# A change to a kernel

A Trainium2 kernel in Tile for eight cores. Each change is traced through the code before it is run; then its result is given, and at the end why.

## The inputs

From the reference program:

~~~python
kernel_name = 'mk_flamingo_gated_d1_seqx_r4_e060ec'
~~~

The reference program's inputs, by name, type and shape, before any split over the cores:

~~~text
x: bfloat16 [32, 128, 512]
ctx_512: bfloat16 [32, 128, 128]
g_xattn: bfloat16 [1]
g_ffn: bfloat16 [1]
L0_ffn_Wg1: bfloat16 [8, 512]
L0_ffn_Wg2: bfloat16 [8, 8]
L0_ffn_Wup: bfloat16 [8, 256, 512]
L0_ffn_bup: bfloat16 [8, 256]
L0_ffn_Wdown: bfloat16 [8, 512, 256]
L0_ffn_bdown: bfloat16 [8, 512]
~~~

## The kernel

This version passes the check below.

~~~python
import concourse.tile as tile
from concourse import bass, mybir
from concourse.masks import make_identity
BF = mybir.dt.bfloat16
F32 = mybir.dt.float32
AF = mybir.ActivationFunctionType
ALU = mybir.AluOpType
AX = mybir.AxisListType
CORES = ("core_a", "core_b", "hbm")
GROUPS = [list(range(8))]
def input_shard_spec():
    return {
        "x": (CORES, None, None),
        "ctx_512": (CORES, None, None),
        "L0_ffn_Wup": (CORES, None, None),
        "L0_ffn_Wdown": (CORES, None, None),
    }
def kernel(tc, ins, outs):
    nc = tc.nc
    x, ctx = ins["x"], ins["ctx_512"]
    out = outs[0]
    NB = 4
    with (
        tc.sbuf_pool(name="const", bufs=1) as cp,
        tc.sbuf_pool(name="work", bufs=2) as wp,
        tc.psum_pool(name="ps", bufs=1) as pp,
    ):
        def ps(shape, dt, tag, bufs):
            return pp.tile(shape, dt, name=tag, tag=tag, bufs=bufs)
        xt = [cp.tile([128, 512], BF, name=f"xt{b}") for b in range(NB)]
        ct = cp.tile([128, NB, 128], BF, name="ct")
        wu = cp.tile([128, 2, 512], BF, name="wu")
        wd = cp.tile([128, 4, 256], BF, name="wd")
        nc.sync.dma_start(out=xt[0][:], in_=x[0])
        nc.scalar.dma_start(out=ct[:], in_=ctx.rearrange("b s d -> s b d"))
        nc.sync.dma_start(out=xt[1][:], in_=x[1])
        nc.scalar.dma_start(out=wu[:], in_=ins["L0_ffn_Wup"][0].rearrange("(c p) d -> p c d", p=128))
        nc.sync.dma_start(out=wd[:], in_=ins["L0_ffn_Wdown"][0].rearrange("(c p) h -> p c h", p=128))
        nc.sync.dma_start(out=xt[2][:], in_=x[2])
        nc.sync.dma_start(out=xt[3][:], in_=x[3])
        bup_r = cp.tile([16, 128], BF, name="bup_r")
        wg1_r = cp.tile([8, 512], BF, name="wg1_r")
        wg2_r = cp.tile([8, 8], BF, name="wg2_r")
        bdn = cp.tile([8, 512], BF, name="bdn")
        gx = cp.tile([128, 2], BF, name="gx")
        nc.sync.dma_start(out=gx[:, 0:1], in_=ins["g_xattn"][:].partition_broadcast(128))
        nc.sync.dma_start(out=gx[:, 1:2], in_=ins["g_ffn"][:].partition_broadcast(128))
        nc.sync.dma_start(out=bup_r[:], in_=ins["L0_ffn_bup"].rearrange("e (c p) -> (e c) p", p=128))
        nc.sync.dma_start(out=wg1_r[:], in_=ins["L0_ffn_Wg1"][:, :])
        nc.sync.dma_start(out=wg2_r[:], in_=ins["L0_ffn_Wg2"][:, :])
        nc.sync.dma_start(out=bdn[:], in_=ins["L0_ffn_bdown"][:, :])
        mh = cp.tile([128, 1], F32, name="mh")
        nc.gpsimd.memset(mh[:], -0.5)
        ident = cp.tile([128, 128], BF, name="ident")
        make_identity(nc, ident[:])
        ctm = cp.tile([128, NB, 2, 128], BF, name="ctm")
        nc.vector.memset(ctm[:], 0.0)
        vx = cp.tile([128, NB, 8, 17], BF, name="vx")
        nc.vector.memset(vx[:], 1.0)
        c5 = ct[:].rearrange("p b (r i d) -> p b r i d", r=4, i=2)
        m5 = ctm[:].rearrange("p b j (r i d) -> p b j r i d", r=4, i=2)
        for i in range(2):
            nc.gpsimd.tensor_copy(m5[:, :, i, :, i, :], c5[:, :, :, i, :])
        tg = cp.tile([128, 2], F32, name="tg")
        sel = cp.tile([8, 8, 128], BF, name="sel")
        k8 = cp.tile([128, NB, 8], F32, name="k8")
        x2 = [cp.tile([128, 512], BF, name=f"x2{b}") for b in range(NB)]
        xT = [cp.tile([128, 4, 256], BF, name=f"xT{h}") for h in range(2)]
        eu = cp.tile([128, 8, 1024], BF, name="eu")
        ed = cp.tile([128, 8, 1024], BF, name="ed")
        mu = cp.tile([128, 1024], BF, name="mu")
        md = cp.tile([128, 1024], BF, name="md")
        ev = [cp.tile([128, 8, 512], BF, name=f"ev{i}") for i in range(NB)]
        ym = [cp.tile([128, 512], BF, name=f"ym{i}") for i in range(NB)]
        bup = cp.tile([128, 16], F32, name="bup")
        buph = cp.tile([128, 16], F32, name="buph")
        wg1 = cp.tile([128, 32], BF, name="wg1")
        wg2 = cp.tile([8, 8], BF, name="wg2")
        kp = cp.tile([128, NB, 2, 128], BF, name="kp")
        qT = [cp.tile([128, 512], BF, name=f"qT{b}") for b in range(NB)]
        def stats(src):
            st = wp.tile([128, 6], F32, name="st")
            mv = wp.tile([128, 2], F32, name="mv")
            ve = wp.tile([128, 1], F32, name="ve")
            rs = wp.tile([128, 1], F32, name="rs")
            nc.vector.bn_stats(st[:], src)
            nc.vector.bn_aggr(mv[:], st[:])
            nc.vector.tensor_scalar(ve[:], mv[:, 1:2], 1e-5, None, ALU.add)
            nc.gpsimd.tensor_tensor(rs[:], ve[:], mh[:], ALU.pow)
            return mv, rs
        def query(b):
            mv, rs = stats(xt[b][:])
            xn = wp.tile([128, 512], BF, name="xn")
            src = xt[b][:].rearrange("p (k g d) -> p k g d", g=4, d=16)
            dst = xn[:].rearrange("p (g k d) -> p k g d", g=4, d=16)
            if b == 0:
                nc.vector.tensor_scalar(dst, src, mv[:, 0:1], rs[:], ALU.subtract, ALU.mult)
            else:
                nc.gpsimd.tensor_scalar(dst, src, mv[:, 0:1], rs[:], ALU.subtract, ALU.mult)
            pq = ps([128, 512], BF, "m", 2)
            for g in range(4):
                nc.tensor.transpose(pq[:, g * 128:(g + 1) * 128], xn[:, g * 128:(g + 1) * 128], ident[:])
            nc.vector.tensor_copy(qT[b][:], pq[:])
        def scores(b):
            pT = wp.tile([128, 8, 512], BF, name="pT")
            for i in range(2):
                for r in range(4):
                    sp = ps([128, 512], F32, "s", 4)
                    nc.tensor.matmul(sp[:], lhsT=kp[32 * r:32 * r + 32, b, i, :], rhs=qT[b][32 * r:32 * r + 32, :], start=True, stop=True)
                    nc.scalar.activation(pT[:, 2 * r + i, :], sp[:], AF.Exp, scale=0.25)
            return pT
        def attend(b, pT):
            t = wp.tile([128, 512], BF, name="t")
            for hf in range(2):
                po = ps([128, 16, 17], F32, "o", 2)
                for i in range(2):
                    for rr in range(2):
                        kk = 2 * rr + i
                        kv = hf * 4 + kk
                        for g in range(4):
                            nc.tensor.matmul(po[:, kk * 4 + g, :], lhsT=pT[:, kv, g * 128:(g + 1) * 128], rhs=vx[:, b, kv, :], start=True, stop=True)
                rc = wp.tile([128, 16], F32, name="rc")
                nc.vector.reciprocal(rc[:], po[:, :, 16])
                nc.vector.scalar_tensor_tensor(
                    t[:, hf * 256:(hf + 1) * 256].rearrange("p (h d) -> p h d", d=16),
                    po[:, :, 0:16], tg[:, 0:1], rc[:].unsqueeze(2).to_broadcast([128, 16, 16]), ALU.mult, ALU.mult)
            nc.vector.tensor_add(x2[b][:], t[:], xt[b][:])
        def norm2(b):
            mv, rs = stats(x2[b][:])
            xm = wp.tile([128, 512], BF, name="xm")
            nc.vector.tensor_scalar(xm[:], x2[b][:], mv[:, 0:1], rs[:], ALU.subtract, ALU.mult)
            pq = ps([128, 512], BF, "m", 2)
            for dc in range(4):
                nc.tensor.transpose(pq[:, dc * 128:(dc + 1) * 128], xm[:, dc * 128:(dc + 1) * 128], ident[:])
            o = (b % 2) * 128
            nc.vector.tensor_copy(xT[b // 2][:, :, o:o + 128], pq[:].rearrange("p (c t) -> p c t", c=4))
        def gate(h):
            pz = ps([8, 256], F32, "m", 2)
            for dc in range(4):
                nc.tensor.matmul(pz[:], lhsT=wg1[:, dc * 8:dc * 8 + 8], rhs=xT[h][:, dc, :], start=dc == 0, stop=dc == 3)
            th = wp.tile([8, 256], BF, name="th")
            nc.scalar.activation(th[:], pz[:], AF.Tanh)
            pl = ps([128, 2, 8], F32, "m", 2)
            for j in range(2):
                nc.tensor.matmul(pl[:, j, :], lhsT=th[:, j * 128:(j + 1) * 128], rhs=wg2[:], start=True, stop=True)
            lg = wp.tile([128, 2, 8], F32, name="lg")
            nc.vector.tensor_copy(lg[:], pl[:])
            t8 = wp.tile([128, 2, 8], F32, name="t8")
            lr = wp.tile([128, 2, 8], F32, name="lr")
            mm = wp.tile([128, 2], F32, name="mm")
            for j in range(2):
                nc.vector.max(t8[:, j, :], lg[:, j, :])
            kk = k8[:, 2 * h:2 * h + 2, :]
            nc.vector.tensor_copy(kk[:, :, 0:2], t8[:, :, 0:2])
            nc.vector.tensor_tensor(mm[:], t8[:, :, 0], t8[:, :, 1], ALU.add)
            for j in range(2):
                nc.vector.match_replace(lr[:, j, :], kk[:, j, :], lg[:, j, :], -3.0e38)
            nc.vector.scalar_tensor_tensor(lg[:], mm[:].unsqueeze(2).to_broadcast([128, 2, 8]), -0.5, lg[:], ALU.mult, ALU.add)
            nc.scalar.activation(t8[:], lg[:], AF.Tanh)
            nc.vector.tensor_scalar(lr[:], lr[:], -1.0e38, 0.5, ALU.is_lt, ALU.mult)
            sc = wp.tile([128, 2, 8], BF, name="sc")
            nc.vector.scalar_tensor_tensor(sc[:], t8[:], 1.0, lr[:], ALU.add, ALU.mult)
            pc = ps([8, 256], BF, "m", 2)
            for j in range(2):
                nc.tensor.transpose(pc[:, j * 128:(j + 1) * 128], sc[:, j, :], ident[:])
            scT = wp.tile([8, 256], BF, name="scT")
            nc.vector.tensor_copy(scT[:], pc[:])
            bc = wp.tile([128, 8, 256], BF, name="bc")
            for e2 in range(4):
                pb = ps([128, 2, 256], F32, "m", 2)
                for j in range(2):
                    nc.tensor.matmul(pb[:, j, :], lhsT=sel[:, 2 * e2 + j, :], rhs=scT[:], start=True, stop=True)
                nc.scalar.activation(bc[:, 2 * e2:2 * e2 + 2, :], pb[:], AF.Copy, scale=0.5)
            return scT, bc
        def up(h, bc):
            h2 = wp.tile([128, 16, 256], BF, name="h2")
            for e in range(8):
                pu = ps([128, 2, 256], F32, "s", 4)
                for hc in range(2):
                    for dc in range(4):
                        nc.tensor.matmul(pu[:, hc, :], lhsT=wuT[:, e, dc, hc * 128:(hc + 1) * 128], rhs=xT[h][:, dc, :], start=dc == 0, stop=dc == 3)
                w = wp.tile([128, 2, 256], BF, name="w", bufs=4)
                th = wp.tile([128, 2, 256], F32, name="tu", bufs=4)
                for hc in range(2):
                    k = 2 * e + hc
                    nc.scalar.activation(th[:, hc, :], pu[:, hc, :], AF.Tanh, bias=buph[:, k:k + 1], scale=0.5)
                bce = bc[:, e, :].unsqueeze(1).to_broadcast([128, 2, 256])
                nc.gpsimd.tensor_tensor(th[:], th[:], bce, ALU.mult)
                nc.gpsimd.tensor_tensor(w[:], th[:], bce, ALU.add)
                for hc in range(2):
                    k = 2 * e + hc
                    nc.vector.scalar_tensor_tensor(h2[:, k, :], pu[:, hc, :], bup[:, k:k + 1], w[:, hc, :], ALU.add, ALU.mult)
            return h2
        outv = out.rearrange("(r b) s d -> b s r d", b=NB)
        def down(b, scT, h2, cc):
            o = (b % 2) * 128
            pd = ps([128, 512], F32, "o", 2)
            nc.tensor.matmul(pd[:], lhsT=scT[:, o:o + 128], rhs=bdn[:], start=True, stop=False)
            for eh in range(16):
                nc.tensor.matmul(pd[:], lhsT=h2[:, eh, o:o + 128], rhs=wdT[:, eh // 2, eh % 2, :], start=False, stop=eh == 15)
            nc.vector.scalar_tensor_tensor(ym[b][:], pd[:], tg[:, 1:2], x2[b][:], ALU.mult, ALU.add)
            cc.remote_dma_broadcast_einops(ev[b][:], ym[b][:], remote_sem=cc.sems[2 + b], repeat="R p f -> S p R f")
            cc.wait_inc(cc.sems[2 + b], 16, acquire=[ev[b][:]])
            nc.sync.dma_start(out=outv[b], in_=ev[b][:])
        with tc.collective(
            replica_groups=GROUPS, shared_outs=[eu[:], ed[:]] + [e[:] for e in ev], sems=6
        ) as cc:
            query(0)
            pt = ps([128, 1024], BF, "m", 2)
            for j in range(8):
                nc.tensor.transpose(pt[:, j * 128:(j + 1) * 128], ctm[:, j // 2, j % 2, :], ident[:])
            nc.scalar.copy(kp[:].rearrange("p b i t -> p (b i t)"), pt[:])
            pt = ps([128, 4, 2, 128], BF, "o", 2)
            for dc in range(4):
                for hc in range(2):
                    nc.tensor.transpose(pt[:, dc, hc, :], wu[:, hc, dc * 128:(dc + 1) * 128], ident[:])
            nc.vector.tensor_copy(mu[:], pt[:].rearrange("p a b c -> p (a b c)"))
            cc.remote_dma_broadcast_einops(eu[:], mu[:], remote_sem=cc.sems[0], repeat="R p f -> S p R f")
            cc.wait_inc(cc.sems[0], 16, acquire=[eu[:]])
            pt = ps([128, 2, 4, 128], BF, "o", 2)
            for hc in range(2):
                for oc in range(4):
                    nc.tensor.transpose(pt[:, hc, oc, :], wd[:, oc, hc * 128:(hc + 1) * 128], ident[:])
            nc.vector.tensor_copy(md[:], pt[:].rearrange("p a b c -> p (a b c)"))
            cc.remote_dma_broadcast_einops(ed[:], md[:], remote_sem=cc.sems[1], repeat="R p f -> S p R f")
            cc.wait_inc(cc.sems[1], 16, acquire=[ed[:]])
            wuT = eu[:].rearrange("p e (c h) -> p e c h", c=4)
            wdT = ed[:].rearrange("p e (c o) -> p e c o", c=2)
            nc.gpsimd.tensor_copy(vx[:, :, :, 0:16], ct[:].rearrange("p b (k d) -> p b k d", d=16))
            p0 = scores(0)
            query(1)
            p1 = scores(1)
            nc.scalar.activation(tg[:], gx[:], AF.Tanh)
            attend(0, p0)
            query(2)
            norm2(0)
            pt = ps([128, 1024], BF, "m", 2)
            nc.tensor.transpose(pt[:, 0:16], bup_r[:], ident[0:16, 0:16])
            for dc in range(4):
                nc.tensor.transpose(pt[:, 16 + dc * 8:24 + dc * 8], wg1_r[:, dc * 128:(dc + 1) * 128], ident[0:8, 0:8])
            nc.tensor.transpose(pt[0:8, 48:56], wg2_r[:], ident[0:8, 0:8])
            nc.vector.tensor_copy(bup[:], pt[:, 0:16])
            nc.vector.tensor_copy(wg1[:], pt[:, 16:48])
            nc.vector.tensor_copy(wg2[:], pt[0:8, 48:56])
            nc.gpsimd.tensor_scalar(buph[:], bup[:], 0.5, None, ALU.mult)
            nc.gpsimd.tensor_copy(sel[:], ident[0:8, 0:8].unsqueeze(2).to_broadcast([8, 8, 128]))
            nc.gpsimd.memset(k8[:], 3.0e38)
            p2 = scores(2)
            attend(1, p1)
            norm2(1)
            query(3)
            g0 = gate(0)
            p3 = scores(3)
            attend(2, p2)
            norm2(2)
            h2a = up(0, g0[1])
            attend(3, p3)
            norm2(3)
            g1 = gate(1)
            down(0, g0[0], h2a, cc)
            down(1, g0[0], h2a, cc)
            h2b = up(1, g1[1])
            down(2, g1[0], h2b, cc)
            down(3, g1[0], h2b, cc)
~~~

## The check

Each version is built for the chip and then run in the instruction-level simulator with its race detector on. The run must end, and the outputs must be finite and agree with the reference within bounds. A version can fail by a data race, a semaphore race, a deadlock, NaN or inf, wrong values, a read of memory that it has not written, or a refusal by the build. The simulator fills memory that was never written with NaN and refuses most reads of bytes that still belong to an earlier tile. Tile gives a tile its slot at its first write; tiles of one tag take their slots in the order in which the code first writes them, while other ready work may be reordered; a deadlock over slots is found when the kernel is built.

## Change 1, to the kernel above

~~~diff
--- before.py
+++ after.py
@@ -8,6 +8,7 @@
 AX = mybir.AxisListType
 CORES = ("core_a", "core_b", "hbm")
 GROUPS = [list(range(8))]
+LO, HI = 1.0e-18, 1.0e18
 def input_shard_spec():
     return {
         "x": (CORES, None, None),
@@ -53,19 +54,21 @@
         nc.gpsimd.memset(mh[:], -0.5)
         ident = cp.tile([128, 128], BF, name="ident")
         make_identity(nc, ident[:])
-        ctm = cp.tile([128, NB, 2, 128], BF, name="ctm")
-        nc.vector.memset(ctm[:], 0.0)
+        ones = cp.tile([128, 1], F32, name="ones")
+        mask = cp.tile([128, 8], F32, name="mask")
         vx = cp.tile([128, NB, 8, 17], BF, name="vx")
-        nc.vector.memset(vx[:], 1.0)
-        c5 = ct[:].rearrange("p b (r i d) -> p b r i d", r=4, i=2)
-        m5 = ctm[:].rearrange("p b j (r i d) -> p b j r i d", r=4, i=2)
-        for i in range(2):
-            nc.gpsimd.tensor_copy(m5[:, :, i, :, i, :], c5[:, :, :, i, :])
         tg = cp.tile([128, 2], F32, name="tg")
         sel = cp.tile([8, 8, 128], BF, name="sel")
         k8 = cp.tile([128, NB, 8], F32, name="k8")
+        kTs = cp.tile([128, NB * 128], BF, name="kTs")
+        kp = cp.tile([128, 8, NB, 128], BF, name="kp")
+        rc = cp.tile([128, NB, 2, 16], F32, name="rc")
         x2 = [cp.tile([128, 512], BF, name=f"x2{b}") for b in range(NB)]
+        qT = [cp.tile([128, 512], BF, name=f"qT{b}") for b in range(NB)]
         xT = [cp.tile([128, 4, 256], BF, name=f"xT{h}") for h in range(2)]
+        scT = [cp.tile([8, 256], BF, name=f"scT{h}") for h in range(2)]
+        bc = [cp.tile([128, 8, 256], BF, name=f"bc{h}") for h in range(2)]
+        h2 = [cp.tile([128, 16, 256], BF, name=f"h2{h}") for h in range(2)]
         eu = cp.tile([128, 8, 1024], BF, name="eu")
         ed = cp.tile([128, 8, 1024], BF, name="ed")
         mu = cp.tile([128, 1024], BF, name="mu")
@@ -73,73 +76,70 @@
         ev = [cp.tile([128, 8, 512], BF, name=f"ev{i}") for i in range(NB)]
         ym = [cp.tile([128, 512], BF, name=f"ym{i}") for i in range(NB)]
         bup = cp.tile([128, 16], F32, name="bup")
-        buph = cp.tile([128, 16], F32, name="buph")
         wg1 = cp.tile([128, 32], BF, name="wg1")
         wg2 = cp.tile([8, 8], BF, name="wg2")
-        kp = cp.tile([128, NB, 2, 128], BF, name="kp")
-        qT = [cp.tile([128, 512], BF, name=f"qT{b}") for b in range(NB)]
+        wuT = eu[:].rearrange("p e (c h) -> p e c h", c=4)
+        wdT = ed[:].rearrange("p e (c o) -> p e c o", c=2)
+        outv = out.rearrange("(r b) s d -> b s r d", b=NB)
         def stats(src):
-            st = wp.tile([128, 6], F32, name="st")
-            mv = wp.tile([128, 2], F32, name="mv")
-            ve = wp.tile([128, 1], F32, name="ve")
-            rs = wp.tile([128, 1], F32, name="rs")
+            st = wp.tile([128, 6], F32, name="st", bufs=4)
+            mv = wp.tile([128, 2], F32, name="mv", bufs=4)
+            ve = wp.tile([128, 1], F32, name="ve", bufs=4)
+            rs = wp.tile([128, 1], F32, name="rs", bufs=4)
             nc.vector.bn_stats(st[:], src)
             nc.vector.bn_aggr(mv[:], st[:])
             nc.vector.tensor_scalar(ve[:], mv[:, 1:2], 1e-5, None, ALU.add)
             nc.gpsimd.tensor_tensor(rs[:], ve[:], mh[:], ALU.pow)
             return mv, rs
-        def query(b):
-            mv, rs = stats(xt[b][:])
-            xn = wp.tile([128, 512], BF, name="xn")
+        def center(b, ms):
+            mv, rs = ms
+            xn = wp.tile([128, 512], BF, name="xn", bufs=4)
             src = xt[b][:].rearrange("p (k g d) -> p k g d", g=4, d=16)
             dst = xn[:].rearrange("p (g k d) -> p k g d", g=4, d=16)
-            if b == 0:
+            if b < 2:
                 nc.vector.tensor_scalar(dst, src, mv[:, 0:1], rs[:], ALU.subtract, ALU.mult)
             else:
-                nc.gpsimd.tensor_scalar(dst, src, mv[:, 0:1], rs[:], ALU.subtract, ALU.mult)
+                nm = wp.tile([128, 1], F32, name="nm")
+                nc.gpsimd.tensor_scalar(nm[:], mv[:, 0:1], -1.0, None, ALU.mult)
+                nc.gpsimd.tensor_scalar(dst, src, nm[:], rs[:], ALU.add, ALU.mult)
+            return xn
+        def turn(xn):
             pq = ps([128, 512], BF, "m", 2)
             for g in range(4):
                 nc.tensor.transpose(pq[:, g * 128:(g + 1) * 128], xn[:, g * 128:(g + 1) * 128], ident[:])
-            nc.vector.tensor_copy(qT[b][:], pq[:])
-        def scores(b):
-            pT = wp.tile([128, 8, 512], BF, name="pT")
-            for i in range(2):
-                for r in range(4):
-                    sp = ps([128, 512], F32, "s", 4)
-                    nc.tensor.matmul(sp[:], lhsT=kp[32 * r:32 * r + 32, b, i, :], rhs=qT[b][32 * r:32 * r + 32, :], start=True, stop=True)
-                    nc.scalar.activation(pT[:, 2 * r + i, :], sp[:], AF.Exp, scale=0.25)
-            return pT
-        def attend(b, pT):
-            t = wp.tile([128, 512], BF, name="t")
-            for hf in range(2):
-                po = ps([128, 16, 17], F32, "o", 2)
-                for i in range(2):
-                    for rr in range(2):
-                        kk = 2 * rr + i
-                        kv = hf * 4 + kk
-                        for g in range(4):
-                            nc.tensor.matmul(po[:, kk * 4 + g, :], lhsT=pT[:, kv, g * 128:(g + 1) * 128], rhs=vx[:, b, kv, :], start=True, stop=True)
-                rc = wp.tile([128, 16], F32, name="rc")
-                nc.vector.reciprocal(rc[:], po[:, :, 16])
-                nc.vector.scalar_tensor_tensor(
-                    t[:, hf * 256:(hf + 1) * 256].rearrange("p (h d) -> p h d", d=16),
-                    po[:, :, 0:16], tg[:, 0:1], rc[:].unsqueeze(2).to_broadcast([128, 16, 16]), ALU.mult, ALU.mult)
-            nc.vector.tensor_add(x2[b][:], t[:], xt[b][:])
-        def norm2(b):
-            mv, rs = stats(x2[b][:])
+            return pq
+        def score(b, kv, pT):
+            sp = ps([128, 512], F32, "s", 3)
+            nc.tensor.matmul(sp[:], lhsT=kp[:, kv, b, :], rhs=qT[b][:], start=True, stop=True)
+            nc.scalar.activation(pT[b][:, kv, :], sp[:], AF.Exp, scale=0.25)
+        def pv(b, hf, pT):
+            po = ps([128, 16, 17], F32, "o", 1)
+            for kk in range(4):
+                for g in range(4):
+                    nc.tensor.matmul(po[:, kk * 4 + g, :], lhsT=pT[:, hf * 4 + kk, g * 128:(g + 1) * 128], rhs=vx[:, b, hf * 4 + kk, :], start=True, stop=True)
+            return po
+        def mix(b, hf, po, t):
+            r = rc[:, b, hf, :]
+            nc.vector.reciprocal(r, po[:, :, 16])
+            nc.vector.scalar_tensor_tensor(
+                t[:, hf * 256:(hf + 1) * 256].rearrange("p (h d) -> p h d", d=16),
+                po[:, :, 0:16], tg[:, 0:1], r.unsqueeze(2).to_broadcast([128, 16, 16]), ALU.mult, ALU.mult)
+        def norm2(b, ms):
+            mv, rs = ms
             xm = wp.tile([128, 512], BF, name="xm")
             nc.vector.tensor_scalar(xm[:], x2[b][:], mv[:, 0:1], rs[:], ALU.subtract, ALU.mult)
-            pq = ps([128, 512], BF, "m", 2)
-            for dc in range(4):
-                nc.tensor.transpose(pq[:, dc * 128:(dc + 1) * 128], xm[:, dc * 128:(dc + 1) * 128], ident[:])
+            return xm
+        def put_xT(b, pq):
             o = (b % 2) * 128
             nc.vector.tensor_copy(xT[b // 2][:, :, o:o + 128], pq[:].rearrange("p (c t) -> p c t", c=4))
-        def gate(h):
+        def gate_z(h):
             pz = ps([8, 256], F32, "m", 2)
             for dc in range(4):
                 nc.tensor.matmul(pz[:], lhsT=wg1[:, dc * 8:dc * 8 + 8], rhs=xT[h][:, dc, :], start=dc == 0, stop=dc == 3)
             th = wp.tile([8, 256], BF, name="th")
             nc.scalar.activation(th[:], pz[:], AF.Tanh)
+            return th
+        def gate_top(h, th):
             pl = ps([128, 2, 8], F32, "m", 2)
             for j in range(2):
                 nc.tensor.matmul(pl[:, j, :], lhsT=th[:, j * 128:(j + 1) * 128], rhs=wg2[:], start=True, stop=True)
@@ -160,105 +160,242 @@
             nc.vector.tensor_scalar(lr[:], lr[:], -1.0e38, 0.5, ALU.is_lt, ALU.mult)
             sc = wp.tile([128, 2, 8], BF, name="sc")
             nc.vector.scalar_tensor_tensor(sc[:], t8[:], 1.0, lr[:], ALU.add, ALU.mult)
+            return sc
+        def gate_bc(h, sc):
             pc = ps([8, 256], BF, "m", 2)
             for j in range(2):
                 nc.tensor.transpose(pc[:, j * 128:(j + 1) * 128], sc[:, j, :], ident[:])
-            scT = wp.tile([8, 256], BF, name="scT")
-            nc.vector.tensor_copy(scT[:], pc[:])
-            bc = wp.tile([128, 8, 256], BF, name="bc")
+            nc.vector.tensor_copy(scT[h][:], pc[:])
             for e2 in range(4):
                 pb = ps([128, 2, 256], F32, "m", 2)
                 for j in range(2):
-                    nc.tensor.matmul(pb[:, j, :], lhsT=sel[:, 2 * e2 + j, :], rhs=scT[:], start=True, stop=True)
-                nc.scalar.activation(bc[:, 2 * e2:2 * e2 + 2, :], pb[:], AF.Copy, scale=0.5)
-            return scT, bc
-        def up(h, bc):
-            h2 = wp.tile([128, 16, 256], BF, name="h2")
-            for e in range(8):
-                pu = ps([128, 2, 256], F32, "s", 4)
-                for hc in range(2):
-                    for dc in range(4):
-                        nc.tensor.matmul(pu[:, hc, :], lhsT=wuT[:, e, dc, hc * 128:(hc + 1) * 128], rhs=xT[h][:, dc, :], start=dc == 0, stop=dc == 3)
-                w = wp.tile([128, 2, 256], BF, name="w", bufs=4)
-                th = wp.tile([128, 2, 256], F32, name="tu", bufs=4)
-                for hc in range(2):
-                    k = 2 * e + hc
-                    nc.scalar.activation(th[:, hc, :], pu[:, hc, :], AF.Tanh, bias=buph[:, k:k + 1], scale=0.5)
-                bce = bc[:, e, :].unsqueeze(1).to_broadcast([128, 2, 256])
-                nc.gpsimd.tensor_tensor(th[:], th[:], bce, ALU.mult)
-                nc.gpsimd.tensor_tensor(w[:], th[:], bce, ALU.add)
-                for hc in range(2):
-                    k = 2 * e + hc
-                    nc.vector.scalar_tensor_tensor(h2[:, k, :], pu[:, hc, :], bup[:, k:k + 1], w[:, hc, :], ALU.add, ALU.mult)
-            return h2
-        outv = out.rearrange("(r b) s d -> b s r d", b=NB)
-        def down(b, scT, h2, cc):
+                    nc.tensor.matmul(pb[:, j, :], lhsT=sel[:, 2 * e2 + j, :], rhs=scT[h][:], start=True, stop=True)
+                nc.scalar.copy(bc[h][:, 2 * e2:2 * e2 + 2, :], pb[:])
+        def up(h, e, tag):
+            pu = ps([128, 2, 256], F32, tag, 3 if tag == "s" else 2)
+            for hc in range(2):
+                for dc in range(4):
+                    nc.tensor.matmul(pu[:, hc, :], lhsT=wuT[:, e, dc, hc * 128:(hc + 1) * 128], rhs=xT[h][:, dc, :], start=dc == 0, stop=dc == 3)
+            return pu
+        def park(e, pu):
+            ub = wp.tile([128, 2, 256], BF, name="ub", bufs=4)
+            for hc in range(2):
+                k = 2 * e + hc
+                nc.vector.tensor_scalar(ub[:, hc, :], pu[:, hc, :], bup[:, k:k + 1], None, ALU.add)
+            return ub
+        def gated(h, e, h1):
+            nc.vector.tensor_tensor(h2[h][:, 2 * e:2 * e + 2, :], h1[:], bc[h][:, e, :].unsqueeze(1).to_broadcast([128, 2, 256]), ALU.mult)
+        def silu(h, e, pu):
+            h1 = wp.tile([128, 2, 256], BF, name="h1", bufs=4)
+            for hc in range(2):
+                k = 2 * e + hc
+                nc.scalar.activation(h1[:, hc, :], pu[:, hc, :], AF.Silu, bias=bup[:, k:k + 1])
+            gated(h, e, h1)
+        def silu_parked(h, e, ub):
+            h1 = wp.tile([128, 2, 256], BF, name="h1", bufs=4)
+            nc.scalar.activation(h1[:], ub[:], AF.Silu)
+            gated(h, e, h1)
+        def down(b, tag):
             o = (b % 2) * 128
-            pd = ps([128, 512], F32, "o", 2)
-            nc.tensor.matmul(pd[:], lhsT=scT[:, o:o + 128], rhs=bdn[:], start=True, stop=False)
+            pd = ps([128, 512], F32, tag, 3 if tag == "s" else 1)
+            nc.tensor.matmul(pd[:], lhsT=scT[b // 2][:, o:o + 128], rhs=bdn[:], start=True, stop=False)
             for eh in range(16):
-                nc.tensor.matmul(pd[:], lhsT=h2[:, eh, o:o + 128], rhs=wdT[:, eh // 2, eh % 2, :], start=False, stop=eh == 15)
+                nc.tensor.matmul(pd[:], lhsT=h2[b // 2][:, eh, o:o + 128], rhs=wdT[:, eh // 2, eh % 2, :], start=False, stop=eh == 15)
+            return pd
+        def emit(b, pd, cc):
             nc.vector.scalar_tensor_tensor(ym[b][:], pd[:], tg[:, 1:2], x2[b][:], ALU.mult, ALU.add)
             cc.remote_dma_broadcast_einops(ev[b][:], ym[b][:], remote_sem=cc.sems[2 + b], repeat="R p f -> S p R f")
             cc.wait_inc(cc.sems[2 + b], 16, acquire=[ev[b][:]])
             nc.sync.dma_start(out=outv[b], in_=ev[b][:])
-        with tc.collective(
-            replica_groups=GROUPS, shared_outs=[eu[:], ed[:]] + [e[:] for e in ev], sems=6
-        ) as cc:
-            query(0)
-            pt = ps([128, 1024], BF, "m", 2)
-            for j in range(8):
-                nc.tensor.transpose(pt[:, j * 128:(j + 1) * 128], ctm[:, j // 2, j % 2, :], ident[:])
-            nc.scalar.copy(kp[:].rearrange("p b i t -> p (b i t)"), pt[:])
-            pt = ps([128, 4, 2, 128], BF, "o", 2)
+        def shifted(b):
+            nm = wp.tile([128, 4, 8], BF, name="nmx", bufs=1)
+            mx = wp.tile([128, 4], F32, name="mx", bufs=2)
+            for kv in range(8):
+                sp = ps([128, 4, 128], F32, "s", 3)
+                for g in range(4):
+                    nc.tensor.matmul(sp[:, g, :], lhsT=qT[b][:, g * 128:(g + 1) * 128], rhs=kp[:, kv, b, :], start=True, stop=True)
+                nc.vector.tensor_reduce(mx[:], sp[:], AX.X, ALU.max)
+                nc.vector.tensor_scalar(nm[:, :, kv], mx[:], -1.0, None, ALU.mult)
+            pm = ps([8, 512], BF, "m", 2)
+            for g in range(4):
+                nc.tensor.transpose(pm[:, g * 128:(g + 1) * 128], nm[:, g, :], ident[:])
+            mT = wp.tile([8, 512], BF, name="mT", bufs=1)
+            nc.vector.tensor_copy(mT[:], pm[:])
+            pT = wp.tile([128, 8, 512], BF, name="pT", bufs=4)
+            t = wp.tile([128, 512], BF, name="t", bufs=4)
+            for kv in range(8):
+                sp = ps([128, 512], F32, "s", 3)
+                nc.tensor.matmul(sp[:], lhsT=kp[:, kv, b, :], rhs=qT[b][:], start=True, stop=False)
+                nc.tensor.matmul(sp[:], lhsT=sel[:, kv, :], rhs=mT[:], start=False, stop=True)
+                nc.scalar.activation(pT[:, kv, :], sp[:], AF.Exp, scale=0.25)
+            for hf in range(2):
+                mix(b, hf, pv(b, hf, pT), t)
+            nc.vector.tensor_tensor(x2[b][:], t[:], xt[b][:], ALU.add)
+            put_xT(b, turn(norm2(b, stats(x2[b][:]))))
+        ENG = {mybir.EngineType.Activation, mybir.EngineType.PE, mybir.EngineType.DVE, mybir.EngineType.Pool}
+        with (
+            tc.collective(
+                replica_groups=GROUPS, shared_outs=[eu[:], ed[:]] + [e[:] for e in ev], sems=6
+            ) as cc,
+            tc.manual_schedule(engines=ENG),
+        ):
+            pT = [wp.tile([128, 8, 512], BF, name="pT", bufs=4) for b in range(NB)]
+            t = [wp.tile([128, 512], BF, name="t", bufs=4) for b in range(NB)]
+            nc.vector.memset(ones[:], 1.0)
+            nc.vector.memset(vx[:, :, :, 16:17], 1.0)
+            nc.vector.tensor_reduce(mask[:], ident[:].rearrange("p (k d) -> p k d", d=16), AX.X, ALU.add)
+            l0 = stats(xt[0][:])
+            pk = ps([128, 512], BF, "m", 2)
+            for b in range(NB):
+                nc.tensor.transpose(pk[:, b * 128:(b + 1) * 128], ct[:, b, :], ident[:])
+            for kv in range(4):
+                nc.scalar.activation(kp[:, kv, :, :].rearrange("p b t -> p (b t)"), pk[:], AF.Copy, scale=mask[:, kv:kv + 1])
+            xn = center(0, l0)
+            pq = turn(xn)
+            l1 = stats(xt[1][:])
+            nc.vector.tensor_copy(qT[0][:], pq[:])
+            nc.vector.tensor_copy(kTs[:], pk[:])
+            for kv in range(4, 8):
+                nc.gpsimd.tensor_scalar(kp[:, kv, :, :].rearrange("p b t -> p (b t)"), kTs[:], mask[:, kv:kv + 1], None, ALU.mult)
+            xn = center(1, l1)
+            pw = ps([128, 4, 2, 128], BF, "u", 2)
             for dc in range(4):
                 for hc in range(2):
-                    nc.tensor.transpose(pt[:, dc, hc, :], wu[:, hc, dc * 128:(dc + 1) * 128], ident[:])
-            nc.vector.tensor_copy(mu[:], pt[:].rearrange("p a b c -> p (a b c)"))
+                    nc.tensor.transpose(pw[:, dc, hc, :], wu[:, hc, dc * 128:(dc + 1) * 128], ident[:])
+            for kv in range(3):
+                score(0, kv, pT)
+            nc.vector.tensor_copy(mu[:], pw[:].rearrange("p a b c -> p (a b c)"))
+            pq = turn(xn)
+            nc.gpsimd.tensor_copy(vx[:, :, :, 0:16], ct[:].rearrange("p b (k d) -> p b k d", d=16))
             cc.remote_dma_broadcast_einops(eu[:], mu[:], remote_sem=cc.sems[0], repeat="R p f -> S p R f")
-            cc.wait_inc(cc.sems[0], 16, acquire=[eu[:]])
-            pt = ps([128, 2, 4, 128], BF, "o", 2)
+            nc.vector.tensor_copy(qT[1][:], pq[:])
+            nc.scalar.activation(tg[:], gx[:], AF.Tanh)
+            score(0, 3, pT)
+            pw = ps([128, 2, 4, 128], BF, "u", 2)
             for hc in range(2):
                 for oc in range(4):
-                    nc.tensor.transpose(pt[:, hc, oc, :], wd[:, oc, hc * 128:(hc + 1) * 128], ident[:])
-            nc.vector.tensor_copy(md[:], pt[:].rearrange("p a b c -> p (a b c)"))
+                    nc.tensor.transpose(pw[:, hc, oc, :], wd[:, oc, hc * 128:(hc + 1) * 128], ident[:])
+            nc.vector.tensor_copy(md[:], pw[:].rearrange("p a b c -> p (a b c)"))
+            l2 = stats(xt[2][:])
+            score(0, 4, pT)
+            score(0, 5, pT)
+            score(0, 6, pT)
+            po = pv(0, 0, pT[0])
+            mix(0, 0, po, t[0])
+            xn2 = center(2, l2)
+            l3 = stats(xt[3][:])
+            xn3 = center(3, l3)
             cc.remote_dma_broadcast_einops(ed[:], md[:], remote_sem=cc.sems[1], repeat="R p f -> S p R f")
-            cc.wait_inc(cc.sems[1], 16, acquire=[ed[:]])
-            wuT = eu[:].rearrange("p e (c h) -> p e c h", c=4)
-            wdT = ed[:].rearrange("p e (c o) -> p e c o", c=2)
-            nc.gpsimd.tensor_copy(vx[:, :, :, 0:16], ct[:].rearrange("p b (k d) -> p b k d", d=16))
-            p0 = scores(0)
-            query(1)
-            p1 = scores(1)
-            nc.scalar.activation(tg[:], gx[:], AF.Tanh)
-            attend(0, p0)
-            query(2)
-            norm2(0)
-            pt = ps([128, 1024], BF, "m", 2)
-            nc.tensor.transpose(pt[:, 0:16], bup_r[:], ident[0:16, 0:16])
+            pw = ps([128, 1024], BF, "m", 2)
+            nc.tensor.transpose(pw[:, 0:16], bup_r[:], ident[0:16, 0:16])
             for dc in range(4):
-                nc.tensor.transpose(pt[:, 16 + dc * 8:24 + dc * 8], wg1_r[:, dc * 128:(dc + 1) * 128], ident[0:8, 0:8])
-            nc.tensor.transpose(pt[0:8, 48:56], wg2_r[:], ident[0:8, 0:8])
-            nc.vector.tensor_copy(bup[:], pt[:, 0:16])
-            nc.vector.tensor_copy(wg1[:], pt[:, 16:48])
-            nc.vector.tensor_copy(wg2[:], pt[0:8, 48:56])
-            nc.gpsimd.tensor_scalar(buph[:], bup[:], 0.5, None, ALU.mult)
+                nc.tensor.transpose(pw[:, 16 + dc * 8:24 + dc * 8], wg1_r[:, dc * 128:(dc + 1) * 128], ident[0:8, 0:8])
+            nc.tensor.transpose(pw[0:8, 48:56], wg2_r[:], ident[0:8, 0:8])
+            nc.vector.tensor_copy(bup[:], pw[:, 0:16])
+            nc.vector.tensor_copy(wg1[:], pw[:, 16:48])
+            nc.vector.tensor_copy(wg2[:], pw[0:8, 48:56])
+            score(0, 7, pT)
+            pq = turn(xn2)
+            nc.vector.tensor_copy(qT[2][:], pq[:])
+            for kv in range(3):
+                score(1, kv, pT)
+            po = pv(0, 1, pT[0])
+            mix(0, 1, po, t[0])
+            nc.vector.tensor_tensor(x2[0][:], t[0][:], xt[0][:], ALU.add)
+            n0 = stats(x2[0][:])
             nc.gpsimd.tensor_copy(sel[:], ident[0:8, 0:8].unsqueeze(2).to_broadcast([8, 8, 128]))
             nc.gpsimd.memset(k8[:], 3.0e38)
-            p2 = scores(2)
-            attend(1, p1)
-            norm2(1)
-            query(3)
-            g0 = gate(0)
-            p3 = scores(3)
-            attend(2, p2)
-            norm2(2)
-            h2a = up(0, g0[1])
-            attend(3, p3)
-            norm2(3)
-            g1 = gate(1)
-            down(0, g0[0], h2a, cc)
-            down(1, g0[0], h2a, cc)
-            h2b = up(1, g1[1])
-            down(2, g1[0], h2b, cc)
-            down(3, g1[0], h2b, cc)
+            pq = turn(xn3)
+            nc.vector.tensor_copy(qT[3][:], pq[:])
+            for kv in range(3, 7):
+                score(1, kv, pT)
+            xm = norm2(0, n0)
+            po = pv(1, 0, pT[1])
+            mix(1, 0, po, t[1])
+            score(1, 7, pT)
+            for kv in range(2):
+                score(2, kv, pT)
+            put_xT(0, turn(xm))
+            score(2, 2, pT)
+            po = pv(1, 1, pT[1])
+            mix(1, 1, po, t[1])
+            nc.vector.tensor_tensor(x2[1][:], t[1][:], xt[1][:], ALU.add)
+            n1 = stats(x2[1][:])
+            for kv in range(3, 7):
+                score(2, kv, pT)
+            po = pv(2, 0, pT[2])
+            xm = norm2(1, n1)
+            mix(2, 0, po, t[2])
+            score(2, 7, pT)
+            score(3, 0, pT)
+            pq = turn(xm)
+            score(3, 1, pT)
+            put_xT(1, pq)
+            score(3, 2, pT)
+            po = pv(2, 1, pT[2])
+            th = gate_z(0)
+            mix(2, 1, po, t[2])
+            nc.gpsimd.tensor_tensor(x2[2][:], t[2][:], xt[2][:], ALU.add)
+            cc.wait_inc(cc.sems[0], 16, acquire=[eu[:]])
+            pu = up(0, 0, "u")
+            score(3, 3, pT)
+            ub = [park(0, pu)]
+            sc = gate_top(0, th)
+            score(3, 4, pT)
+            pu = up(0, 1, "u")
+            score(3, 5, pT)
+            n2 = stats(x2[2][:])
+            score(3, 6, pT)
+            ub.append(park(1, pu))
+            po = pv(3, 0, pT[3])
+            xm = norm2(2, n2)
+            mix(3, 0, po, t[3])
+            score(3, 7, pT)
+            pu = up(0, 2, "u")
+            gate_bc(0, sc)
+            ub.append(park(2, pu))
+            put_xT(2, turn(xm))
+            pu = up(0, 3, "u")
+            po = pv(3, 1, pT[3])
+            mix(3, 1, po, t[3])
+            nc.vector.tensor_tensor(x2[3][:], t[3][:], xt[3][:], ALU.add)
+            n3 = stats(x2[3][:])
+            ub.append(park(3, pu))
+            rr = rc[:].rearrange("p b f h -> p (b f h)")
+            lo = wp.tile([128, 2], F32, name="lo", bufs=1)
+            nc.vector.tensor_reduce(lo[:, 0:1], rr, AX.X, ALU.min)
+            nc.vector.tensor_reduce(lo[:, 1:2], rr, AX.X, ALU.max)
+            nc.vector.tensor_scalar(lo[:, 0:1], lo[:, 0:1], LO, None, ALU.is_lt)
+            bad = wp.tile([128, 1], F32, name="bad", bufs=1)
+            nc.vector.scalar_tensor_tensor(bad[:], lo[:, 1:2], HI, lo[:, 0:1], ALU.is_gt, ALU.add)
+            xm = norm2(3, n3)
+            for e in range(4):
+                silu_parked(0, e, ub[e])
+            pus = [up(0, 4, "s"), up(0, 5, "s")]
+            pf = ps([1, 1], F32, "m", 2)
+            nc.tensor.matmul(pf[:], lhsT=bad[:], rhs=ones[:], start=True, stop=True)
+            flag = wp.tile([1, 1], mybir.dt.int32, name="flag", bufs=1)
+            nc.vector.tensor_copy(flag[:], pf[:])
+            put_xT(3, turn(xm))
+            pus += [up(0, 6, "s"), up(0, 7, "u")]
+            for e in range(4, 8):
+                silu(0, e, pus[e - 4])
+            cc.wait_inc(cc.sems[1], 16, acquire=[ed[:]])
+            rv = nc.values_load(flag[0:1, 0:1], engines=tuple(ENG), min_val=0, max_val=256)
+            with tc.If(rv != 0):
+                for b in range(NB):
+                    shifted(b)
+                gate_bc(0, gate_top(0, gate_z(0)))
+                for e in range(8):
+                    silu(0, e, up(0, e, "u"))
+            pd0 = down(0, "o")
+            th = gate_z(1)
+            emit(0, pd0, cc)
+            pd1 = down(1, "s")
+            sc = gate_top(1, th)
+            gate_bc(1, sc)
+            emit(1, pd1, cc)
+            for e in range(8):
+                silu(1, e, up(1, e, "us"[e % 2]))
+            emit(2, down(2, "o"), cc)
+            emit(3, down(3, "s"), cc)
~~~

### Trace

1. The diff in order.
 - Constants `LO, HI` are added.
 - `ctm` and its copies go; `ones`, `mask`, `kTs`, an eight-way `kp`, `rc`, and persistent `scT`, `bc`, `h2` arrive. `buph` goes.
 - `stats` gets bufs=4. `query` splits into `center` and `turn`; `scores` into `score`; `attend` into `pv` and `mix`; `gate` into three parts.
 - `up` is re-cut with `park`, `silu`, `silu_parked`, `gated`. `down` and `emit` separate.
 - `shifted` is new, a fallback under `tc.If`.
 - The body runs under `tc.manual_schedule(engines=ENG)`. PSUM tags become m 2, u 2, s 3, o 1.
 - Both `cc.wait_inc` calls for `eu` and `ed` move later.

2. PSUM space: 2+2+3+1 = 8 banks. The largest tiles are `[128, 1024]` BF and `[128, 512]` F32, 2048 bytes each; `po` is 16·17·4 = 1088 bytes. Eight banks exist, so it fits exactly.

3. SBUF: the const pool is about 137 KB per partition (`ev` 32768, `eu`+`ed` 32768, `h2` 16384, `bc` 8192, `kp` 8192, the rest smaller). The work pool is about 53 KB (`pT` 4·8192, `xn`, `ub`, `h1`, `t` 4096 each). About 190 KB against the 208 KiB that the Trainium skill's SBUF page gives as usable leaves a margin well over 5 KiB.

4. Is the key mask right? `mask` sums `ident` over groups of 16, so `mask[p, kv]` is 1 for p // 16 == kv. `pk` holds ct transposed, rows k·16+d. `kp[:, kv, b, :]` keeps only head kv's rows, and the 128-row contraction with `qT[b]` (rows k·16+d, columns g·128+t) gives head kv's scores. kv 0..3 come from ACT with `scale=mask[:, kv:kv + 1]`, a per-partition scale that the ScalarE page allows; 4..7 come from Pool reading `kTs`, which is SBUF. Legal, and equal to the old split.

5. `pk` is read by ACT (four copies) and DVE (`kTs`). Would the two reads collide in one bank? Tile serialises same-bank accesses of two engines within a tensor, so DVE waits for ACT. The same covers `pu` and `po`.

6. `vx`: DVE memsets column 16, Pool copies columns 0..15 before the first broadcast. `pv` reads all 17. Both parts are written; `pv(0, 0)` waits for both.

7. Pinned order with the "m" slots: pk, pq0, pq1, pw, pq2, pq3, xm0, xm1, pz, pl, pc, pb×4, xm2, pf, xm3. Each needs one of the two slots to be free, for which it is enough that all tiles up to the one two back are released.
 - pq1 needs `pk` or pq0: pq0 is freed by DVE's `qT[0]` copy, `pk` by ACT's copies and then DVE's `kTs` copy, and none of these depends on anything after turn 1.
 - pq2 needs pq1: the `qT[1]` copy comes earlier on DVE.
 - pq3 needs `pw`: the three bias and gate copies precede `qT[2]`.
 - pz needs xm0: `put_xT(0)` is earlier. pl needs xm1: `put_xT(1)` is earlier.
 - pb e2=1 needs `pc`: the `scT` copy follows `mix(3, 0)`, whose `pv(3, 0)` is already issued.
 - xm2 needs pb e2=2, freed by ACT.
 No cycle.

8. "o" has one slot. `pv(2, 1)` needs `mix(2, 0)`; DVE runs `norm2(1)`, `mix(2, 0)`, `put_xT(1)`, while PE runs turn(xm1) before `pv(2, 1)`. Nothing DVE needs before `mix(2, 0)` sits behind `pv(2, 1)`. `pv(3, 0)` needs `mix(2, 1)`, ahead of `park(0)`. `down(0, "o")` needs `mix(3, 1)`. Closed.

9. "u": pw, pw, pu0..pu3, then e=7. `up(0, 2)` needs `park(0)`, `up(0, 3)` needs `park(1)`; both precede `norm2(2)` on DVE and wait only on earlier PE work. e=7 needs `park(2)`. "s": every score is evacuated by its own Exp; e=4, 5, 6 take three slots, and their Silu calls follow the parked ones, which need `ub` and `bc[0]` only downstream. After the branch `pd1` takes "s" and is released by `emit(1)`, before `silu(1, 0, ...)`.

10. Could ACT block PE at `gate_top`? ACT's Tanh on `lg` precedes Exp(3,4). It needs PE's `pl` matmuls, which precede `score(3, 4)` on PE, and DVE's chain, whose `park(0)` needs only `up(0, 0)`. No loop.

11. Work tags: `mv`/`rs` with 4 slots; `n0` reuses l0's after `center(0)`, and `n2` reuses l2's after `center(2)`. `xm` with 2; the third follows turn(xm0). `ub` gets exactly four tiles. `nm` and `nmx` are distinct tags. No stale slot.

12. Scores before values: `pv(1, 0)` follows kv 0..6 of batch 1, `pv(1, 1)` follows kv 7; `pv(2, 0)` follows 0..6, `pv(2, 1)` follows 7; batch 3 likewise. Each `pT` slice is written before use.

13. Gate arithmetic: the old `w` was 0.5·s·(1+tanh(u/2)), times u, which is s·silu(u). The new code uses `AF.Silu` with bias `bup` and multiplies by an unscaled `bc`. Parked experts add the bias on DVE, then Silu without bias. Equal apart from a bf16 rounding of u. `Silu` is in the ScalarE function list.

14. Communication: `cc.sems[0]` is waited on before `up(0, 0, "u")`, the first reader of `eu`; `cc.sems[1]` before the first `down`, the first reader of `ed`. Each semaphore carries one broadcast and one wait for 16. All cores send both payloads before waiting on either, so no cross-core wait cycle appears. `emit` uses `sems[2 + b]` in the same order everywhere.

15. The flag: all eight (b, hf) slices of `rc` are written by `mix` before `rr` is reduced. `bad` is at most 2 per partition, so 256 fits `max_val=256`. The fp32 [1,1] matmul and the int32 copy are legal. With normalised queries the reciprocals should lie far inside 1e-18..1e18, so the branch would not be taken.

16. The branch still has to build. `shifted` takes a fifth `pT`, whose slot was freed after `pv(0, 1)`; its nine-odd "s" tiles are each evacuated in turn. `mT` [8, 512] with `sel` [8, 128] contracts over 8 rows, and accumulates into `sp` with start then stop. All `po`, `pu` and `pf` tiles have been read beforehand. Its instructions run on the four engines in `ENG`, which are those that load `rv`. How the builder lowers a branch inside a pinned schedule and a collective is not printed; nothing printed shows a fault.

17. Weighing: no data, slot or semaphore fault is found. The riskiest new access is the single-slot `po` under a pinned order; `mix(b, hf, po, t)` preceding each next `pv` on work that PE has already issued closes it. The remaining doubt is the conditional block. The forecast is a pass.

Verdict before the run: it passes the check (chance of passing: 77 in 100).

### Result

The version passed the check.

## Why change 1 passed

A near version failed with a data race:

~~~text
concourse.bass_interp.WorkerRaceCondition: Worker process crashed during simulation: 1 (exit code 1), 2 (exit code 1), 3 (exit code 1), 4 (exit code 1), 5 (exit code 1), 6 (exit code 1), 7 (exit code 1), 8 (exit code 1)
Worker 1 raised bass_rust.RaceCondition: Multi-core race on eu_160: prior op issued by core 0, current op issued by core 0 (detected on core 0)
READ(eu_160) without proper synchronization with prior op WRITE(eu_160) that updates collective_0_88 to 4, but this READ only waited on collective_0_88 >= 0.
[cut]
~~~

From that version to this one:

~~~diff
--- before.py
+++ after.py
@@ -337,4 +337,5 @@
             mix(2, 1, po, t[2])
             nc.gpsimd.tensor_tensor(x2[2][:], t[2][:], xt[2][:], ALU.add)
+            cc.wait_inc(cc.sems[0], 16, acquire=[eu[:]])
             pu = up(0, 0, "u")
             score(3, 3, pT)
@@ -380,5 +381,4 @@
             for e in range(4, 8):
                 silu(0, e, pus[e - 4])
-            cc.wait_inc(cc.sems[0], 16, acquire=[eu[:]])
             cc.wait_inc(cc.sems[1], 16, acquire=[ed[:]])
             rv = nc.values_load(flag[0:1, 0:1], engines=tuple(ENG), min_val=0, max_val=256)
~~~

`eu` is filled by the pushes of all eight cores, so no local instruction of a core orders its own reads after that data. The only order comes from `cc.wait_inc(cc.sems[0], 16, acquire=[eu[:]])`. That call executes nothing itself: it declares the count, and of this core's accesses of `eu` only those written after it wait for 16, two from each of eight senders.

The change moves the declaration from directly after the broadcast down to the line before `pu = up(0, 0, "u")`. The first read of `eu` is the `lhsT=wuT[:, e, dc, ...]` matmul inside that call, since `wuT` is a view of `eu`. The declaration therefore still precedes every read. `cc.sems[1]` is likewise declared before the branch and before `down(0, "o")`, the first reader of `wdT`.

The near version declares `sems[0]` after the `silu` loop, behind all eight `up(0, e, ...)` calls. Its message says so: a READ of `eu_160` "only waited on collective_0_88 >= 0", against a WRITE that brings that semaphore to 4. The READ is likely a matmul of `up(0, 0, "u")`; the message names no instruction. The deciding rule is settled from the tools' source, and the message agrees with it.

On a chip. No chip run of this version is shown, and a pass in the simulator leaves that open.

The trace in hindsight. The forecast was right. Step 14 decided it: it names both waits and the first readers of `eu` and `ed`. Step 17 ranks another place, the single-slot `po`, as riskiest; the near run shows the `eu` wait was the one that broke.



Step 16 is false in "nine-odd "s" tiles": `shifted` makes 8 + 8 = 16 per batch.

Step 16 left the lowering of the branch open; the pass settles that it builds and that the simulated run ends. The branch's own arithmetic: not run, if the flag stayed zero as step 15 expects.

To carry over. When a `cc.wait_inc` is moved later in a kernel, find the first read of the acquired buffer, through its views such as `wuT`, and check that the declaration still stands before it in the code.
